# A change to a kernel

A Trainium2 kernel in raw Bass. Each change is traced through the code before it is run; then its result is given, and at the end why.

## The inputs

The reference program's inputs, by name, type and shape:

~~~text
x: float32 [8, 256, 128]
ctx_1024: float32 [8, 256, 128]
mask_BxS2_bf1: bool [8, 256]
L0_xattn_w_q: float32 [128, 128]
L0_xattn_w_k: float32 [128, 128]
L0_xattn_w_v: float32 [128, 128]
L0_xattn_w_o: float32 [128, 128]
L0_ffn_w_gate: int32 [384, 128]
L0_ffn_w_up: int32 [384, 128]
L0_ffn_w_down: int32 [128, 384]
~~~

## The kernel

This version passes the check below. Parts that the changes do not touch are left out, as marked.

~~~python
from contextlib import ExitStack
import concourse.bass as bass
from concourse import mybir
F32 = mybir.dt.float32
BF16 = mybir.dt.bfloat16
I32 = mybir.dt.int32
U8 = mybir.dt.uint8
ALU = mybir.AluOpType
ACT = mybir.ActivationFunctionType
AX = mybir.AxisListType
P = 128
HEADS = 16
DK = 8
PARTS = 3
PRODUCTS = 6
Q_GROUPS = ((2, 1, 3), (1, 4, 2), (0, 1, 1))
K_GROUPS = ((0, 1, 3), (3, 2, 2), (4, 1, 1))
SPREAD = DK * PRODUCTS
MASK_ROW = SPREAD
SHIFT_ROW = MASK_ROW + 1
MAX_ROWS = MASK_ROW + 1
ROWS = SHIFT_ROW + 2
HALF_ROWS = 64
RING = 16
LANES = 4
QUADS = HEADS // LANES
VCOLS = 32
V_RING = 4
WEIGHT_SCALE = 1.0 / 127.0
EPS = 1e-5
ONES_PAIR = 1.0 + 0x3F80 / 2.0**23
def build(nc, x, ctxT, mask, wkq_in, wvo_in, wff_in, out):
    _, B, TT, D = x.shape
    S = TT * P
    HALF = HEADS // 2
    CH = 3
    LAST = B - 1
    SCALE = float(DK) ** -0.5
    with ExitStack() as ctx:
        def sb(name, shape, dt):
            return ctx.enter_context(nc.sbuf_tensor(name, shape, dt))
        def bank(name):
            return ctx.enter_context(nc.psum_tensor(name, [P, 512], F32))
        def sem(name):
            return ctx.enter_context(nc.semaphore(name))
        score_bank = [bank(f"score_bank{i}") for i in range(2)]
        max_bank = [bank(f"max_bank{i}") for i in range(2)]
        pv_bank, post_bank, ffn_bank, prep_bank = (bank(f"{n}_bank") for n in ("pv", "post", "ffn", "prep"))
        k_rows = [nc.dram_tensor(f"k_rows{b}", [SPREAD, HEADS * S], BF16, kind="Internal") for b in range(B)]
        q_rows = [nc.dram_tensor(f"q_rows{b}", [SPREAD, HEADS * S], BF16, kind="Internal") for b in range(B)]
        ident = sb("ident", [P, P], F32)
        ident_bf = sb("ident_bf", [P, P], BF16)
        minus_half = sb("minus_half", [P, B * TT], F32)
# ... lines 54 to 60 left out
        x_all = sb("x_all", [P, B, TT, D], F32)
# ... lines 62 to 64 left out
        q_ops = [sb(f"q_ops{i}", [P, HEADS, S], BF16) for i in range(2)]
        k_ops = [sb(f"k_ops{i}", [P, HEADS, S], BF16) for i in range(2)]
        v_ops = [sb(f"v_ops{i}", [P, TT, HEADS // 2, 2, VCOLS], F32) for i in range(V_RING)]
        kq_f = sb("kq_f", [P, 2 * S], F32)
        kq_rest = sb("kq_rest", [P, 2 * S], F32)
        kq_parts = sb("kq_parts", [P, 2, PARTS, 2 * S], BF16)
# ... lines 71 to 92 left out
        hidden = sb("hidden", [P, 2, CH, S], F32)
        x_in = [sem(f"x_in{i}") for i in range(3)]
        ctx_in = [sem(f"ctx_in{i}") for i in range(4)]
        wkq_loaded, wvo_loaded, wff_loaded, mask_loaded = (sem(f"{w}_loaded") for w in ("wkq", "wvo", "wff", "mask"))
        k_bounced = [sem(f"k_bounced{b}") for b in range(B)]
        q_bounced = [sem(f"q_bounced{b}") for b in range(B)]
        k_spread = [sem(f"k_spread{b}") for b in range(B)]
        q_spread = [sem(f"q_spread{b}") for b in range(B)]
        k_half, q_half = ([sem(f"{n}_half{g}") for g in range(2)] for n in "kq")
        shift_spread = [[sem(f"shift_spread{b}_{g}") for g in range(2)] for b in range(B)]
        stored = sem("stored")
        ident_zero, ident_ready, consts_ready = sem("ident_zero"), sem("ident_ready"), sem("consts_ready")
        q_filled, k_filled = [sem(f"q_filled{i}") for i in range(2)], [sem(f"k_filled{i}") for i in range(2)]
        v_zero, v_filled = sem("v_zero"), sem("v_filled")
        v_zero23, v_filled23 = sem("v_zero23"), sem("v_filled23")
        mask_sub, mask_ready = sem("mask_sub"), sem("mask_ready")
        table_loaded, wff_ready = sem("table_loaded"), sem("wff_ready")
        k_proj, q_proj, kq_proj, v_proj = sem("k_proj"), sem("q_proj"), sem("kq_proj"), sem("v_proj")
# ... lines 111 to 116 left out
        k_part1, k_part2, q_part1, q_part2 = (sem(n) for n in ("k_part1", "k_part2", "q_part1", "q_part2"))
        kq_copied = sem("kq_copied")
        xn1_t_ready, xn2_t_ready, attn_t_ready = sem("xn1_t_ready"), sem("xn2_t_ready"), sem("attn_t_ready")
        v_ready, max_t_ready, tanh_ready = sem("v_ready"), sem("max_t_ready"), sem("tanh_ready")
# ... lines 121 to 123 left out
        k_rest, k0_part3, q_rest, q0_part3 = (sem(n) for n in ("k_rest", "k0_part3", "q_rest", "q0_part3"))
# ... lines 125 to 132 left out
        block = ctx.enter_context(nc.Block())
        def rows(ops, b, n):
            first = HALF_ROWS * (b % 2)
            return ops[(b // 2) % 2][first:first + n]
        def x_wait(eng, b):
            eng.wait_ge(x_in[min(b, 2)], 16)
        def ctx_wait(eng, b):
            eng.wait_ge(ctx_in[(0, 1, 2, 2, 3, 3, 3, 3)[b]], 16)
        def from_dram(eng, b, side):
            dram, ops, wrote, landed = ((q_rows, q_ops, q_bounced, q_spread), (k_rows, k_ops, k_bounced, k_spread))[side]
            eng.wait_ge(wrote[b], 16 * PARTS)
            if b >= 4:
                eng.wait_ge(scores_ready, HEADS * (b - 3))
            eng.dma_start(rows(ops, b, SPREAD).rearrange("r h s -> r (h s)"), dram[b].ap()).then_inc(landed[b], 16)
        def half_from_dram(eng, side, g):
            dram, ops, landed = ((q_rows, q_ops, q_half), (k_rows, k_ops, k_half))[side]
            eng.dma_start(rows(ops, 0, SPREAD)[:, HALF * g:HALF * (g + 1)].rearrange("r h s -> r (h s)"),
                          dram[0].ap()[:, HALF * S * g:HALF * S * (g + 1)]).then_inc(landed[g], 16)
        def spread_mask(eng, b):
            first = HALF_ROWS * (b % 2) + MASK_ROW
            eng.dma_start(k_ops[(b // 2) % 2][first:first + 1],
                          mask_bias[b:b + 1, :].rearrange("o (n s) -> o n s", n=1).broadcast_to([1, HEADS, S]))\
                .then_inc(k_spread[b], 16)
        @block.sync
        def _(sp):
            def to_dram(b, side, part):
                dram, groups, landed = ((q_rows, Q_GROUPS, q_bounced), (k_rows, K_GROUPS, k_bounced))[side]
                first, stride, n = groups[part]
                of = kq_parts[:, b % 2, part, S * (1 - side):S * (2 - side)]
                to = dram[b].ap()
                row = HEADS * S
                sp.dma_start(bass.AP(to.tensor, first * DK * row, [(S, P), (stride * DK * row, n), (1, S)]),
                             bass.AP(of.tensor, of.offset, [of.ap[0], (0, n), of.ap[1]])).then_inc(landed[b], 16)
            def spread_shift(b, g):
                first = HALF_ROWS * (b % 2) + SHIFT_ROW
                sp.wait_ge(max_t_ready, 2 * b + g + 1)
                sp.dma_start(q_ops[(b // 2) % 2][first:first + 2, HALF * g:HALF * (g + 1)], max_t[g][:, :])\
                    .then_inc(shift_spread[b][g], 16)
            def store(b):
                sp.wait_ge(y_done, b + 1)
                sp.dma_start(out[:, b], y[:, b]).then_inc(stored, 16)
            sp.dma_start(ctx_all[:, 0], ctxT[:, 0]).then_inc(ctx_in[0], 16)
            sp.dma_start(x_all[:, 0], x[:, 0]).then_inc(x_in[0], 16)
            sp.dma_start(x_all[:, 1], x[:, 1]).then_inc(x_in[1], 16)
            sp.dma_start(ctx_all[:, 1], ctxT[:, 1]).then_inc(ctx_in[1], 16)
            sp.dma_start(x_all[:, 2:B], x[:, 2:B]).then_inc(x_in[2], 16)
            for part, done in enumerate((k_part1, k_part2, k0_part3)):
                sp.wait_ge(done, 1)
                to_dram(0, 1, part)
            for part, done in enumerate((q_part1, q_part2, q0_part3)):
                sp.wait_ge(done, 1)
                to_dram(0, 0, part)
            sp.wait_ge(q_filled[0], 1)
            sp.wait_ge(q_bounced[0], 16 * PARTS)
            for g in range(2):
                half_from_dram(sp, 0, g)
            sp.dma_start(ctx_all[:, 2:4], ctxT[:, 2:4]).then_inc(ctx_in[2], 16)
            for part, done in enumerate((k_part1, k_part2, k1_part3)):
                sp.wait_ge(done, 1 if part == 2 else 2)
                to_dram(1, 1, part)
            for part, done in enumerate((q_part1, q_part2, q1_part3)):
                sp.wait_ge(done, 1 if part == 2 else 2)
                to_dram(1, 0, part)
            sp.wait_ge(k_filled[0], 1)
            from_dram(sp, 1, 1)
            spread_mask(sp, 1)
            from_dram(sp, 1, 0)
            sp.dma_start(wff_int[:, :, :], wff_in).then_inc(wff_loaded, 16)
            spread_shift(0, 0)
            sp.dma_start(ctx_all[:, 4:B], ctxT[:, 4:B]).then_inc(ctx_in[3], 16)
            for b in range(B):
                spread_shift(b, 1)
                if b + 2 < B:
                    for side in (1, 0):
                        for part, done in enumerate((part1_done, part2_done, part3_done)):
                            sp.wait_ge(done, b + 1)
                            to_dram(b + 2, side, part)
                if b >= 3:
                    store(b - 3)
                if b + 2 < B:
                    if b == 0:
                        sp.wait_ge(k_filled[1], 1)
                        sp.wait_ge(q_filled[1], 1)
                    from_dram(sp, b + 2, 1)
                    spread_mask(sp, b + 2)
# ... lines 218 to 227 left out
        def _(pe):
            def scores(b, k, t):
                n = HEADS * b + k
                if t == 0:
                    if k % HALF == 0:
                        pe.wait_ge(shift_spread[b][k // HALF], 16)
                    if n >= 2:
                        pe.wait_ge(probs_ready, n - 1)
                mm = pe.matmul(score_bank[k % 2][:, t * S:(t + 1) * S], rows(k_ops, b, ROWS)[:, k, t * P:(t + 1) * P],
                               rows(q_ops, b, ROWS)[:, k, :], start=True, stop=True)
                if t == TT - 1:
                    mm.then_inc(scores_ready, 1)
            def max_scores(b, k, t):
                n = HEADS * b + k
                if t == 0:
                    if b == 0 and k % HALF == 0:
                        pe.wait_ge(k_spread[0], 16)
                        pe.wait_ge(k_half[k // HALF], 16)
                        pe.wait_ge(q_half[k // HALF], 16)
                    elif k == 0:
                        pe.wait_ge(k_spread[b], 32)
                        pe.wait_ge(q_spread[b], 16)
# ... lines 250 to 254 left out
                if t == TT - 1:
                    mm.then_inc(max_scores_ready, 1)
            def turn_xn1(b, to):
                pe.wait_ge(xn1_done, b + 1)
                for t in range(TT):
                    mm = pe.transpose(to[:, t * P:(t + 1) * P], xn1[:, t], ident[:, :])
                mm.then_inc(xn1_turned, 1)
            def project_k(b, to):
                ctx_wait(pe, b)
                return pe.matmul(to, wkq[:, 0], ctx_all[:, b], start=True, stop=True)
            def project_q(b, to):
                pe.wait_ge(xn1_t_ready, b + 1)
                return pe.matmul(to, wkq[:, 1], xn1_t[:, :], start=True, stop=True)
            def project_v(b, to):
                for t in range(TT):
                    mm = pe.matmul(to[:, t * P:(t + 1) * P], ctx_all[:, b, t * P:(t + 1) * P], wvo[:, 0],
                                   start=True, stop=True)
                mm.then_inc(v_proj, 1)
            def turn_max(b, g, to):
                pe.wait_ge(max_part2, 2 * b + g + 1)
                turned = to[:, :].bitcast(BF16)
                for t in range(TT):
                    mm = pe.transpose(turned[0:2 * HALF, t * P:(t + 1) * P],
                                      max_parts[:, g, t].rearrange("p i h -> p (i h)"), ident_bf[:, :])
                mm.then_inc(max_turned, 1)
            def times_v(b, quad):
                pe.wait_ge(probs_ready, HEADS * b + LANES * (quad + 1))
                if quad == 0:
                    pe.wait_ge(v_ready, b + 1)
                    if b:
                        pe.wait_ge(pv_copied, b)
                g, s = quad // 2, quad % 2
                for t in range(TT):
                    for lane in range(LANES):
                        mm = pe.matmul(pv_bank[VCOLS * lane:VCOLS * (lane + 1), g * S:(g + 1) * S],
                                       v_ops[b % V_RING][:, t, LANES * g + lane, s],
                                       probs[:, (LANES * quad + lane) % RING, t],
                                       start=quad == 0 and t == 0, stop=quad == QUADS - 1 and t == TT - 1,
                                       skip_group_check=True)
                mm.then_inc(pv_done, 1)
# ... lines 295 to 305 left out
            def turn_attn(b):
                pe.wait_ge(attn_done, b + 1)
                for t in range(TT):
                    mm = pe.transpose(post_bank[:, t * P:(t + 1) * P],
                                      attn[:, t].rearrange("p g l s d -> p (g l s d)"), ident[:, :])
                mm.then_inc(attn_turned, 1)
            def project_attn(b):
                pe.wait_ge(attn_t_ready, b + 1)
                for t in range(TT):
                    mm = pe.matmul(post_bank[:, t * P:(t + 1) * P], attn_t[:, t * P:(t + 1) * P], wvo[:, 1],
                                   start=True, stop=True)
                mm.then_inc(attn_proj, 1)
            def turn_xn2(b):
                pe.wait_ge(xn2_done, b + 1)
                for t in range(TT):
                    mm = pe.transpose(post_bank[:, t * P:(t + 1) * P], xn2[:, t], ident[:, :])
                mm.then_inc(xn2_turned, 1)
# ... lines 323 to 325 left out
            def project_up(b, c, to):
                pe.matmul(to[:, S:2 * S], wff[:, 2 * c + 1], xn2_t[:, :], start=True, stop=True).then_inc(gate_up, 1)
            def project_gate_up(b, c, to):
                project_gate(b, c, to)
                project_up(b, c, to)
            def project_down(b, t, to):
                pe.wait_ge(hidden_done, CH * (b + 1))
                for c in range(CH):
                    mm = pe.matmul(to[:, t * P:(t + 1) * P], hidden[:, b % 2, c, t * P:(t + 1) * P], wff[:, 2 * CH + c],
                                   start=c == 0, stop=c == CH - 1)
                if t == TT - 1:
                    mm.then_inc(down_done, 1)
# ... lines 338 to 345 left out
            def both(b, k):
                for n in (k, k + 1):
                    for t in range(TT):
                        scores(b, n, t)
                        if b < LAST:
                            max_scores(b + 1, n, t)
            def keep_warm(n, to):
                for _ in range(n):
                    pe.matmul(to[:, 0:P], ident_bf[:, :], ident_bf[:, :], start=True, stop=True)
            def max_head(b, k):
                for t in range(TT):
                    max_scores(b, k, t)
            pe.wait_ge(ident_ready, 2)
            keep_warm(18, pv_bank)
            pe.wait_ge(wkq_loaded, 16)
            project_k(0, score_bank[0][:, 0:S]).then_inc(k_proj, 1)
            project_k(1, max_bank[0][:, 0:S]).then_inc(k_proj, 1)
            keep_warm(16, pv_bank)
            turn_xn1(0, score_bank[1])
            keep_warm(6, pv_bank)
            project_q(0, ffn_bank[:, 0:S]).then_inc(q_proj, 1)
            pe.wait_ge(wvo_loaded, 16)
            project_v(0, post_bank)
            turn_xn1(1, prep_bank)
            keep_warm(6, pv_bank)
            project_q(1, score_bank[1][:, 0:S]).then_inc(q_proj, 1)
            pe.wait_ge(v_ready, 1)
            project_v(1, post_bank)
            keep_warm(40, pv_bank)
            pe.wait_ge(k_rest, 2)
            for k in range(HEADS):
                max_head(0, k)
                keep_warm(4, pv_bank)
                if k == 3:
                    turn_xn1(2, prep_bank)
                if k == 6:
                    pe.wait_ge(xn1_t_ready, 3)
                    project_k(2, prep_bank[:, 0:S])
                    project_q(2, prep_bank[:, S:2 * S]).then_inc(kq_proj, 1)
                if k == 9:
                    pe.wait_ge(v_ready, 2)
                    turn_max(0, 0, post_bank)
                if k == 11:
                    pe.wait_ge(kq_copied, 1)
                    turn_xn1(3, prep_bank)
                if k == 14:
                    pe.wait_ge(xn1_t_ready, 4)
                    project_k(3, prep_bank[:, 0:S])
                    project_q(3, prep_bank[:, S:2 * S]).then_inc(kq_proj, 1)
            pe.wait_ge(q_rest, 2)
            for b in range(LAST):
                prep = 1 <= b < B - 3
                both(b, 0)
                if b >= 2:
                    turn_xn2(b - 2)
                if b == 0:
                    pe.wait_ge(kq_copied, 2)
                elif b + 2 < B:
                    pe.wait_ge(v_ready, b + 3)
                else:
                    pe.wait_ge(max_t_ready, 2 * b + 1)
                turn_max(b, 1, prep_bank)
                if b >= 1:
                    times_v(b - 1, 3)
                both(b, 2)
                if b == 0:
                    pe.wait_ge(max_t_ready, 2)
                    project_v(2, prep_bank)
                if prep:
                    pe.wait_ge(max_t_ready, 2 * b + 2)
                    turn_xn1(b + 3, prep_bank)
                if b >= 3:
                    project_down(b - 3, 0, ffn_bank)
                    project_down(b - 3, 1, ffn_bank)
                both(b, 4)
                if b >= 1:
                    turn_pv(b - 1)
                if b >= 2:
                    if b >= 3:
                        pe.wait_ge(y_done, b - 2)
                    else:
                        pe.wait_ge(wff_ready, 1)
                    project_gate_up(b - 2, 0, ffn_bank)
                both(b, 6)
                if prep:
                    pe.wait_ge(xn1_t_ready, b + 4)
                    project_k(b + 3, prep_bank[:, 0:S])
                    project_q(b + 3, prep_bank[:, S:2 * S]).then_inc(kq_proj, 1)
                if b >= 1:
                    turn_attn(b - 1)
                both(b, 8)
                times_v(b, 0)
                if b == 0:
                    pe.wait_ge(v_ready, 3)
                elif prep:
                    pe.wait_ge(kq_copied, b + 2)
                else:
                    pe.wait_ge(max_t_ready, 2 * b + 2)
                turn_max(b + 1, 0, prep_bank)
                if b >= 1:
                    project_attn(b - 1)
                both(b, 10)
                if b >= 2:
                    pe.wait_ge(hidden_done, CH * (b - 2) + 1)
                    project_gate_up(b - 2, 1, ffn_bank)
                both(b, 12)
                times_v(b, 1)
# ... lines 453 to 471 left out
            turn_attn(b - 1)
            pe.wait_ge(max_done, HEADS * B)
            project_gate_up(b - 2, 0, max_bank[0])
            both(b, 6)
# ... lines 476 to 499 left out
            project_down(b - 2, 1, prep_bank)
            pe.wait_ge(probs_ready, HEADS * B)
            turn_xn2(b)
            project_gate_up(b, 0, score_bank[0])
# ... lines 504 to 511 left out
        def _(act):
            def exp(b, k):
                n = HEADS * b + k
                if k % LANES == 0 and n >= RING:
                    act.wait_ge(pv_done, n // LANES - RING // LANES + 1)
                act.wait_ge(scores_ready, n + 1)
                act.activation(probs[:, k % RING].rearrange("p t s -> p (t s)"), score_bank[k % 2][:, :], ACT.Exp,
                               scale=SCALE).then_inc(probs_ready, 1)
# ... lines 520 to 531 left out
            def copy_attn_t(b):
                act.wait_ge(attn_turned, b + 1)
                if b:
                    act.wait_ge(attn_proj, b)
                act.activation(attn_t[:, :], post_bank[:, 0:S], ACT.Copy).then_inc(attn_t_ready, 1)
            def copy_xn1_t(b, of):
                act.wait_ge(xn1_turned, b + 1)
                if b:
                    if b <= 2:
                        act.wait_ge(q_proj, b)
                    else:
                        act.wait_ge(kq_proj, b - 2)
                act.activation(xn1_t[:, :], of[:, 0:S], ACT.Copy).then_inc(xn1_t_ready, 1)
            def copy_xn2_t(b):
                act.wait_ge(xn2_turned, b + 1)
                if b:
                    act.wait_ge(gate_up, CH * b)
                act.activation(xn2_t[:, :], post_bank[:, 0:S], ACT.Copy).then_inc(xn2_t_ready, 1)
            def copy_kq(b):
                act.wait_ge(kq_proj, b - 1)
                if b > 2:
                    act.wait_ge(rest_done, b - 2)
                act.activation(kq_f[:, :], prep_bank[:, :], ACT.Copy).then_inc(kq_copied, 1)
            def part1(b, part, proj, of, lo, done):
                act.wait_ge(proj, b + 1)
                act.activation(kq_parts[:, b, part, lo:lo + S], of, ACT.Copy).then_inc(done, 1)
            def place_v(b, of):
                act.wait_ge(v_proj, b + 1)
                if b < 2:
                    act.wait_ge(v_filled, b + 1)
                elif b < V_RING:
                    act.wait_ge(v_filled23, b - 1)
                else:
                    act.wait_ge(pv_done, QUADS * (b - V_RING + 1))
                to = v_ops[b % V_RING][:, :, :, :, :]
                act.activation(bass.AP(to.tensor, to.offset, [to.ap[0], (2 * VCOLS, TT * HEADS // 2), (VCOLS + DK, 2),
                                                              (1, DK)]),
                               of[:, 0:TT * D].rearrange("p (n s d) -> p n s d", s=2, d=DK), ACT.Copy)\
                    .then_inc(v_ready, 1)
            def fill_v(i):
                to = v_ops[i][:, :, :, :, :]
                act.activation(to.rearrange("p t n s c -> p (t n s c)"),
                               ident[:, 0:1].broadcast_to([P, TT * HEADS * VCOLS]), ACT.Copy, scale=0.0)\
                    .then_inc(v_zero23, 1)
                act.wait_ge(v_zero23, i - 1)
                act.activation(bass.AP(to.tensor, to.offset + 2 * DK, [to.ap[0], (2 * VCOLS, TT * HEADS // 2),
                                                                       (VCOLS + 1, 2)]),
                               ident[:, 0:1].rearrange("p (a b) -> p a b", a=1).broadcast_to([P, TT * HEADS // 2, 2]),
                               ACT.Copy, bias=1.0, scale=0.0).then_inc(v_filled23, 1)
            def gate_tanh(b, c, of):
                n = CH * b + c
                act.wait_ge(gate_up, n + 1)
                if n >= 2:
                    act.wait_ge(gated_done, n - 1)
                act.activation(tanh[:, n % 2], of[:, 0:S], ACT.Tanh, scale=0.5 * WEIGHT_SCALE).then_inc(tanh_ready, 1)
# ... lines 587 to 591 left out
            act.activation(k_ops[1][:, :, :].rearrange("p h s -> p (h s)").bitcast(F32),
                           ident[:, 0:1].broadcast_to([P, HEADS * S // 2]), ACT.Copy, bias=ONES_PAIR, scale=0.0)\
                .then_inc(k_filled[1], 1)
            part1(0, 0, k_proj, score_bank[0][:, 0:S], 0, k_part1)
            part1(0, 1, k_rest, kq_rest[:, 0:S], 0, k_part2)
            part1(1, 0, k_proj, max_bank[0][:, 0:S], 0, k_part1)
            copy_xn1_t(0, score_bank[1])
            part1(0, 0, q_proj, ffn_bank[:, 0:S], S, q_part1)
            part1(1, 1, k_rest, kq_f[:, 0:S], 0, k_part2)
            part1(0, 1, q_rest, kq_rest[:, S:2 * S], S, q_part2)
            act.wait_ge(mask_ready, 1)
            act.wait_ge(k_filled[0], 1)
            spread_mask(act, 0)
            act.wait_ge(k_bounced[0], 16 * PARTS)
            for g in range(2):
                half_from_dram(act, 1, g)
            place_v(0, post_bank)
            copy_xn1_t(1, prep_bank)
            part1(1, 0, q_proj, score_bank[1][:, 0:S], S, q_part1)
            part1(1, 1, q_rest, kq_f[:, S:2 * S], S, q_part2)
            place_v(1, post_bank)
            fill_v(2)
            fill_v(3)
            copy_xn1_t(2, prep_bank)
            copy_kq(2)
            copy_max_t(0, 0, post_bank)
            copy_xn1_t(3, prep_bank)
            act.wait_ge(wff_loaded, 16)
            act.activation(wff[:, :, :], wff_int[:, :, :], ACT.Copy).then_inc(wff_ready, 1)
            copy_kq(3)
            for b in range(LAST):
# ... lines 623 to 629 left out
                if b >= 1:
                    copy_pv(b - 1)
                else:
                    place_v(2, prep_bank)
                exp(b, 4)
                exp(b, 5)
                if 1 <= b < B - 3:
                    copy_xn1_t(b + 3, prep_bank)
                if b >= 2:
                    gate_tanh(b - 2, 0, ffn_bank)
                exp(b, 6)
                exp(b, 7)
                if 1 <= b < B - 3:
                    copy_kq(b + 3)
                if b >= 1:
                    copy_attn_t(b - 1)
                exp(b, 8)
                exp(b, 9)
                copy_max_t(b + 1, 0, prep_bank)
                exp(b, 10)
                exp(b, 11)
# ... lines 651 to 691 left out
        def _(dve):
            def head_max(b, k):
                dve.wait_ge(max_scores_ready, HEADS * b + k + 1)
                dve.tensor_reduce(neg_max[:, b % 2, :, k], max_bank[k % 2][:, :].rearrange("p (t s) -> p t s", t=TT),
                                  AX.X, ALU.max, negate=True).then_inc(max_done, 1)
            def parts_of_max(b, g):
                of = neg_max[:, b % 2, :, HALF * g:HALF * (g + 1)]
                dve.wait_ge(max_done, HEADS * b + HALF * (g + 1))
                dve.tensor_copy(max_parts[:, g, :, 0], of).then_inc(max_part1, 1)
                dve.wait_ge(max_part1, 2 * b + g + 1)
                dve.tensor_tensor(max_parts[:, g, :, 1], of, max_parts[:, g, :, 0], ALU.subtract)\
                    .then_inc(max_part2, 1)
            def stats_of_x(b):
                x_wait(dve, b)
                for t in range(TT):
                    ins = dve.bn_stats(stats1[:, b, t], x_all[:, b, t])
                ins.then_inc(stats1_done, 1)
            def moments_of_x(b):
                dve.wait_ge(stats1_done, b + 1)
                for t in range(TT):
                    ins = dve.bn_aggr(moments1[:, b, t], stats1[:, b, t])
                ins.then_inc(moments1_done, 1)
            def eps_of_x(b):
                dve.wait_ge(moments1_done, b + 1)
                dve.tensor_scalar(var1[:, TT * b:TT * (b + 1)], moments1[:, b, :, 1], EPS, None, ALU.add)\
                    .then_inc(var1_done, 1)
            def normalise_x(b):
                dve.wait_ge(rstd1_done, b + 1)
                if b:
                    dve.wait_ge(xn1_turned, b)
                for t in range(TT):
                    n = TT * b + t
                    ins = dve.tensor_scalar(xn1[:, t], x_all[:, b, t], moments1[:, b, t, 0:1], rstd1[:, n:n + 1],
                                            ALU.subtract, ALU.mult)
                ins.then_inc(xn1_done, 1)
            def rest(b, part1, of, to, lo, done):
                dve.wait_ge(part1, b + 1)
                dve.tensor_tensor(to[:, lo:lo + S], of, kq_parts[:, b, 0, lo:lo + S], ALU.subtract).then_inc(done, 1)
            def part3(part2, lo, done):
                dve.wait_ge(part2, 1)
                dve.tensor_tensor(kq_parts[:, 0, 2, lo:lo + S], kq_rest[:, lo:lo + S], kq_parts[:, 0, 1, lo:lo + S],
                                  ALU.subtract).then_inc(done, 1)
            def reciprocals(b):
                dve.wait_ge(pv_turned, b + 1)
                turned = post_bank[:, :].rearrange("p (n c) -> p n c", c=VCOLS)
                dve.reciprocal(recip[:, :, :], turned[:, :, 2 * DK:2 * DK + 2]).then_inc(recip_done, 1)
            def normalise(b):
                dve.wait_ge(recip_done, b + 1)
# ... lines 740 to 764 left out
            def hide(b, c, of):
                n = CH * b + c
                dve.wait_ge(tanh_ready, n + 1)
                dve.scalar_tensor_tensor(out=gated[:, n % 2], in0=tanh[:, n % 2], scalar=1.0, in1=of[:, 0:S],
                                         op0=ALU.add, op1=ALU.mult).then_inc(gated_done, 1)
                dve.wait_ge(gated_done, n + 1)
                dve.tensor_tensor(hidden[:, b % 2, c], of[:, S:2 * S], gated[:, n % 2], ALU.mult).then_inc(hidden_done, 1)
# ... lines 772 to 776 left out
            def normalise_x1(b):
                dve.wait_ge(rstd2_done, b + 1)
                dve.wait_ge(xn2_turned, b)
                for t in range(TT):
                    ins = dve.tensor_scalar(xn2[:, t], x1[:, b, t], moments2[:, t, 0:1], rstd2[:, t:t + 1],
                                            ALU.subtract, ALU.mult)
                ins.then_inc(xn2_done, 1)
            def fill_q(i):
                dve.memset(q_ops[i][:, :, :].rearrange("p h s -> p (h s)").bitcast(F32), ONES_PAIR)\
                    .then_inc(q_filled[i], 1)
            fill_q(0)
            fill_q(1)
            stats_of_x(0)
            moments_of_x(0)
            eps_of_x(0)
            rest(0, k_part1, score_bank[0][:, 0:S], kq_rest, 0, k_rest)
            part3(k_part2, 0, k0_part3)
            normalise_x(0)
            stats_of_x(1)
            moments_of_x(1)
            eps_of_x(1)
            rest(1, k_part1, max_bank[0][:, 0:S], kq_f, 0, k_rest)
            dve.wait_ge(mask_loaded, 16)
            dve.tensor_scalar(mask_f[:, :], mask_u8[:, :], -1.0, 3e38, ALU.add, ALU.mult).then_inc(mask_sub, 1)
            normalise_x(1)
            rest(0, q_part1, ffn_bank[:, 0:S], kq_rest, S, q_rest)
            dve.wait_ge(mask_sub, 1)
            dve.tensor_scalar(mask_bias[:, :], mask_f[:, :], 1e3, None, ALU.mult).then_inc(mask_ready, 1)
            part3(q_part2, S, q0_part3)
            stats_of_x(2)
            moments_of_x(2)
            eps_of_x(2)
            rest(1, q_part1, score_bank[1][:, 0:S], kq_f, S, q_rest)
            stats_of_x(3)
            moments_of_x(3)
            eps_of_x(3)
            for k in range(HEADS):
                head_max(0, k)
                if k == HALF - 1:
                    parts_of_max(0, 0)
            parts_of_max(0, 1)
            for b in range(LAST):
# ... lines 819 to 832 left out
                head_max(b + 1, 7)
                if b >= 2:
                    hide(b - 2, 0, ffn_bank)
                if b < 2:
                    for c in range(2 * b + 4, 2 * b + 6):
                        stats_of_x(c)
                        moments_of_x(c)
                        eps_of_x(c)
                head_max(b + 1, 8)
                head_max(b + 1, 9)
                if b >= 1:
# ... lines 844 to 890 left out
        def _(pool):
            def root_of_x(b):
                pool.wait_ge(var1_done, b + 1)
                pool.tensor_tensor(rstd1[:, TT * b:TT * (b + 1)], var1[:, TT * b:TT * (b + 1)],
                                   minus_half[:, TT * b:TT * (b + 1)], ALU.pow).then_inc(rstd1_done, 1)
            def normalise_x(b):
                pool.wait_ge(rstd1_done, b + 1)
                pool.wait_ge(xn1_turned, b)
                for t in range(TT):
                    n = TT * b + t
                    ins = pool.tensor_scalar(xn1[:, t], x_all[:, b, t], moments1[:, b, t, 0:1], rstd1[:, n:n + 1],
                                             ALU.subtract, ALU.mult)
                ins.then_inc(xn1_done, 1)
            def part3_of_1(part2, lo, done):
                pool.wait_ge(part2, 2)
                pool.tensor_tensor(kq_parts[:, 1, 2, lo:lo + S], kq_f[:, lo:lo + S], kq_parts[:, 1, 1, lo:lo + S],
                                   ALU.subtract).then_inc(done, 1)
            def split_kq(b):
                pool.wait_ge(kq_copied, b - 1)
                pool.wait_ge(k_bounced[b - 2], 16 * PARTS)
                pool.wait_ge(q_bounced[b - 2], 16 * PARTS)
                pool.tensor_copy(kq_parts[:, b % 2, 0], kq_f[:, :]).then_inc(part1_done, 1)
                pool.wait_ge(part1_done, b - 1)
                pool.tensor_tensor(kq_rest[:, :], kq_f[:, :], kq_parts[:, b % 2, 0], ALU.subtract)\
                    .then_inc(rest_done, 1)
                pool.wait_ge(rest_done, b - 1)
                pool.tensor_copy(kq_parts[:, b % 2, 1], kq_rest[:, :]).then_inc(part2_done, 1)
            def part3_kq(b):
                pool.wait_ge(part2_done, b - 1)
                pool.tensor_tensor(kq_parts[:, b % 2, 2], kq_rest[:, :], kq_parts[:, b % 2, 1], ALU.subtract)\
                    .then_inc(part3_done, 1)
            def parts_of_max(b, g):
                of = neg_max[:, b % 2, :, HALF * g:HALF * (g + 1)]
                pool.wait_ge(max_done, HEADS * b + HALF * (g + 1))
                pool.tensor_copy(max_parts[:, g, :, 0], of).then_inc(max_part1, 1)
                pool.wait_ge(max_part1, 2 * b + g + 1)
                pool.tensor_tensor(max_parts[:, g, :, 1], of, max_parts[:, g, :, 0], ALU.subtract)\
                    .then_inc(max_part2, 1)
            def root_of_x1(b):
                pool.wait_ge(var2_done, b + 1)
                pool.tensor_tensor(rstd2[:, :], var2[:, :], minus_half[:, 0:TT], ALU.pow).then_inc(rstd2_done, 1)
# ... lines 932 to 939 left out
            def fill_v(i):
                to = v_ops[i][:, :, :, :, :]
                pool.memset(to, 0.0).then_inc(v_zero, 1)
                pool.wait_ge(v_zero, i + 1)
                pool.memset(bass.AP(to.tensor, to.offset + 2 * DK, [to.ap[0], (2 * VCOLS, TT * HEADS // 2),
                                                                    (VCOLS + 1, 2)]), 1.0).then_inc(v_filled, 1)
# ... lines 946 to 949 left out
            for m in (ident, ident_bf):
                pool.affine_select(out=m[:, :], in_=m[:, :], compare_op=ALU.not_equal, fill=1.0, base=0,
                                   pattern=[[-1, P]], channel_multiplier=1).then_inc(ident_ready, 1)
            pool.memset(k_ops[0][:, :, :].rearrange("p h s -> p (h s)").bitcast(F32), ONES_PAIR)\
                .then_inc(k_filled[0], 1)
            pool.wait_ge(consts_ready, 1)
            fill_v(0)
            fill_v(1)
            root_of_x(0)
            root_of_x(1)
            part3_of_1(k_part2, 0, k1_part3)
            part3_of_1(q_part2, S, q1_part3)
            root_of_x(2)
            normalise_x(2)
            root_of_x(3)
            normalise_x(3)
            split_kq(2)
            part3_kq(2)
            for b in range(LAST):
                if 1 <= b < B - 3:
                    normalise_x(b + 3)
                if b == 0:
                    split_kq(3)
                    part3_kq(3)
                parts_of_max(b + 1, 0)
                if 1 <= b < B - 3:
                    split_kq(b + 3)
                    part3_kq(b + 3)
                if b + 4 < B:
                    root_of_x(b + 4)
                if b >= 1:
                    root_of_x1(b - 1)
                    normalise_x1(b - 1)
# ... lines 983 to 985 left out
INPUTS = ("x", "ctxT", "mask", "w_kq", "w_vo", "w_ff")
def kernel(x, ctx_1024, mask_BxS2_bf1, L0_xattn_w_q, L0_xattn_w_k, L0_xattn_w_v, L0_xattn_w_o, L0_ffn_w_gate,
# ... lines 988 to 1013 left out
    aps = [nc.dram_tensor(name, arrays[name].shape, mybir.dt.from_np(arrays[name].dtype), kind="ExternalInput").ap()
           for name in INPUTS]
    out = nc.dram_tensor("out", by_row.shape, F32, kind="ExternalOutput").ap()
# ... lines 1017 to 1020 left out
~~~

## The check

Each version is built for the chip and then run in the instruction-level simulator with its race detector on. The run must end, and the outputs must be finite and agree with the reference within bounds. A version can fail by a data race, a semaphore race, a deadlock, NaN or inf, wrong values, a read of memory that it has not written, or a refusal by the build. The simulator fills memory that was never written with NaN and refuses most reads of bytes that still belong to an earlier tile. The race detector takes semaphore waits and drains, with what follows from them, as order. Queue order serves between TensorE's matmuls and transposes, except in the row-tile case below; on another engine it does not order a compute instruction's write after an earlier compute instruction's read, whatever the distance. It also counts as data races, when nothing orders them, two engines on one PSUM bank and 32-partition quadrant, reads included; two matmuls from different row tiles of one tiling mode into one bank and quadrant; and two Pool instructions in which different Q7 cores both read or both write the same 16 partitions, the cores being counted from each operand's start partition. A wait on an engine's compute instruction covers its earlier compute instructions. Most reads of SBUF or PSUM bytes last written under another tensor's name are refused, padding included.

## Change 1, to the kernel above

~~~diff
--- before.py
+++ after.py
@@ -46,8 +46,8 @@
         score_bank = [bank(f"score_bank{i}") for i in range(2)]
         max_bank = [bank(f"max_bank{i}") for i in range(2)]
         pv_bank, post_bank, ffn_bank, prep_bank = (bank(f"{n}_bank") for n in ("pv", "post", "ffn", "prep"))
-        k_rows = [nc.dram_tensor(f"k_rows{b}", [SPREAD, HEADS * S], BF16, kind="Internal") for b in range(B)]
-        q_rows = [nc.dram_tensor(f"q_rows{b}", [SPREAD, HEADS * S], BF16, kind="Internal") for b in range(B)]
+        k_rows = {b: nc.dram_tensor(f"k_rows{b}", [SPREAD, HEADS * S], BF16, kind="Internal") for b in range(1, B)}
+        q_rows = {b: nc.dram_tensor(f"q_rows{b}", [SPREAD, HEADS * S], BF16, kind="Internal") for b in range(1, B)}
         ident = sb("ident", [P, P], F32)
         ident_bf = sb("ident_bf", [P, P], BF16)
         minus_half = sb("minus_half", [P, B * TT], F32)
@@ -94,11 +94,11 @@
         x_in = [sem(f"x_in{i}") for i in range(3)]
         ctx_in = [sem(f"ctx_in{i}") for i in range(4)]
         wkq_loaded, wvo_loaded, wff_loaded, mask_loaded = (sem(f"{w}_loaded") for w in ("wkq", "wvo", "wff", "mask"))
-        k_bounced = [sem(f"k_bounced{b}") for b in range(B)]
-        q_bounced = [sem(f"q_bounced{b}") for b in range(B)]
+        k_bounced = {b: sem(f"k_bounced{b}") for b in range(1, B)}
+        q_bounced = {b: sem(f"q_bounced{b}") for b in range(1, B)}
         k_spread = [sem(f"k_spread{b}") for b in range(B)]
         q_spread = [sem(f"q_spread{b}") for b in range(B)]
-        k_half, q_half = ([sem(f"{n}_half{g}") for g in range(2)] for n in "kq")
+        k_direct, q_direct = sem("k_direct"), sem("q_direct")
         shift_spread = [[sem(f"shift_spread{b}_{g}") for g in range(2)] for b in range(B)]
         stored = sem("stored")
         ident_zero, ident_ready, consts_ready = sem("ident_zero"), sem("ident_ready"), sem("consts_ready")
@@ -144,10 +144,12 @@
             if b >= 4:
                 eng.wait_ge(scores_ready, HEADS * (b - 3))
             eng.dma_start(rows(ops, b, SPREAD).rearrange("r h s -> r (h s)"), dram[b].ap()).then_inc(landed[b], 16)
-        def half_from_dram(eng, side, g):
-            dram, ops, landed = ((q_rows, q_ops, q_half), (k_rows, k_ops, k_half))[side]
-            eng.dma_start(rows(ops, 0, SPREAD)[:, HALF * g:HALF * (g + 1)].rearrange("r h s -> r (h s)"),
-                          dram[0].ap()[:, HALF * S * g:HALF * S * (g + 1)]).then_inc(landed[g], 16)
+        def spread_part(eng, side, part, n):
+            ops, groups, landed = ((q_ops, Q_GROUPS, q_direct), (k_ops, K_GROUPS, k_direct))[side]
+            first, stride, _ = groups[part]
+            row = DK * (first + stride * n)
+            eng.dma_start(rows(ops, 0, SPREAD)[row:row + DK], kq_parts[:, 0, part, S * (1 - side):S * (2 - side)])\
+                .then_inc(landed, 16)
         def spread_mask(eng, b):
             first = HALF_ROWS * (b % 2) + MASK_ROW
             eng.dma_start(k_ops[(b // 2) % 2][first:first + 1],
@@ -171,21 +173,24 @@
             def store(b):
                 sp.wait_ge(y_done, b + 1)
                 sp.dma_start(out[:, b], y[:, b]).then_inc(stored, 16)
+            sp.dma_start(x_all[:, 0], x[:, 0]).then_inc(x_in[0], 16)
             sp.dma_start(ctx_all[:, 0], ctxT[:, 0]).then_inc(ctx_in[0], 16)
-            sp.dma_start(x_all[:, 0], x[:, 0]).then_inc(x_in[0], 16)
             sp.dma_start(x_all[:, 1], x[:, 1]).then_inc(x_in[1], 16)
             sp.dma_start(ctx_all[:, 1], ctxT[:, 1]).then_inc(ctx_in[1], 16)
             sp.dma_start(x_all[:, 2:B], x[:, 2:B]).then_inc(x_in[2], 16)
+            sp.wait_ge(k_filled[0], 1)
             for part, done in enumerate((k_part1, k_part2, k0_part3)):
                 sp.wait_ge(done, 1)
-                to_dram(0, 1, part)
-            for part, done in enumerate((q_part1, q_part2, q0_part3)):
-                sp.wait_ge(done, 1)
-                to_dram(0, 0, part)
+                for n in range(K_GROUPS[part][2]):
+                    spread_part(sp, 1, part, n)
             sp.wait_ge(q_filled[0], 1)
-            sp.wait_ge(q_bounced[0], 16 * PARTS)
-            for g in range(2):
-                half_from_dram(sp, 0, g)
+            sp.wait_ge(q_part1, 1)
+            spread_part(sp, 0, 0, 0)
+            spread_part(sp, 0, 0, 1)
+            sp.wait_ge(q_part2, 1)
+            spread_part(sp, 0, 1, 0)
+            sp.wait_ge(q0_part3, 1)
+            spread_part(sp, 0, 2, 0)
             sp.dma_start(ctx_all[:, 2:4], ctxT[:, 2:4]).then_inc(ctx_in[2], 16)
             for part, done in enumerate((k_part1, k_part2, k1_part3)):
                 sp.wait_ge(done, 1 if part == 2 else 2)
@@ -193,8 +198,8 @@
             for part, done in enumerate((q_part1, q_part2, q1_part3)):
                 sp.wait_ge(done, 1 if part == 2 else 2)
                 to_dram(1, 0, part)
-            sp.wait_ge(k_filled[0], 1)
             from_dram(sp, 1, 1)
+            sp.wait_ge(mask_ready, 1)
             spread_mask(sp, 1)
             from_dram(sp, 1, 0)
             sp.dma_start(wff_int[:, :, :], wff_in).then_inc(wff_loaded, 16)
@@ -240,10 +245,10 @@
             def max_scores(b, k, t):
                 n = HEADS * b + k
                 if t == 0:
-                    if b == 0 and k % HALF == 0:
+                    if b == 0 and k == 0:
                         pe.wait_ge(k_spread[0], 16)
-                        pe.wait_ge(k_half[k // HALF], 16)
-                        pe.wait_ge(q_half[k // HALF], 16)
+                        pe.wait_ge(k_direct, 16 * PRODUCTS)
+                        pe.wait_ge(q_direct, 16 * PRODUCTS)
                     elif k == 0:
                         pe.wait_ge(k_spread[b], 32)
                         pe.wait_ge(q_spread[b], 16)
@@ -359,43 +364,44 @@
             keep_warm(18, pv_bank)
             pe.wait_ge(wkq_loaded, 16)
             project_k(0, score_bank[0][:, 0:S]).then_inc(k_proj, 1)
+            turn_xn1(0, score_bank[1])
             project_k(1, max_bank[0][:, 0:S]).then_inc(k_proj, 1)
-            keep_warm(16, pv_bank)
-            turn_xn1(0, score_bank[1])
-            keep_warm(6, pv_bank)
             project_q(0, ffn_bank[:, 0:S]).then_inc(q_proj, 1)
             pe.wait_ge(wvo_loaded, 16)
             project_v(0, post_bank)
             turn_xn1(1, prep_bank)
             keep_warm(6, pv_bank)
             project_q(1, score_bank[1][:, 0:S]).then_inc(q_proj, 1)
-            pe.wait_ge(v_ready, 1)
-            project_v(1, post_bank)
             keep_warm(40, pv_bank)
             pe.wait_ge(k_rest, 2)
             for k in range(HEADS):
                 max_head(0, k)
                 keep_warm(4, pv_bank)
-                if k == 3:
+                if k == 1:
+                    pe.wait_ge(v_ready, 1)
+                    project_v(1, post_bank)
+                if k == 4:
                     turn_xn1(2, prep_bank)
-                if k == 6:
+                if k == 8:
                     pe.wait_ge(xn1_t_ready, 3)
                     project_k(2, prep_bank[:, 0:S])
                     project_q(2, prep_bank[:, S:2 * S]).then_inc(kq_proj, 1)
-                if k == 9:
+                if k == 10:
                     pe.wait_ge(v_ready, 2)
                     turn_max(0, 0, post_bank)
                 if k == 11:
                     pe.wait_ge(kq_copied, 1)
                     turn_xn1(3, prep_bank)
-                if k == 14:
+                if k == 15:
                     pe.wait_ge(xn1_t_ready, 4)
                     project_k(3, prep_bank[:, 0:S])
                     project_q(3, prep_bank[:, S:2 * S]).then_inc(kq_proj, 1)
             pe.wait_ge(q_rest, 2)
             for b in range(LAST):
-                prep = 1 <= b < B - 3
+                prep = b < B - 4
                 both(b, 0)
+                if b == 0:
+                    keep_warm(8, post_bank)
                 if b >= 2:
                     turn_xn2(b - 2)
                 if b == 0:
@@ -409,15 +415,20 @@
                     times_v(b - 1, 3)
                 both(b, 2)
                 if b == 0:
+                    keep_warm(4, post_bank)
                     pe.wait_ge(max_t_ready, 2)
                     project_v(2, prep_bank)
-                if prep:
+                elif prep:
                     pe.wait_ge(max_t_ready, 2 * b + 2)
-                    turn_xn1(b + 3, prep_bank)
+                    turn_xn1(b + 4, prep_bank)
                 if b >= 3:
                     project_down(b - 3, 0, ffn_bank)
                     project_down(b - 3, 1, ffn_bank)
                 both(b, 4)
+                if b == 0:
+                    keep_warm(4, post_bank)
+                    pe.wait_ge(v_ready, 3)
+                    turn_xn1(4, prep_bank)
                 if b >= 1:
                     turn_pv(b - 1)
                 if b >= 2:
@@ -428,23 +439,23 @@
                     project_gate_up(b - 2, 0, ffn_bank)
                 both(b, 6)
                 if prep:
-                    pe.wait_ge(xn1_t_ready, b + 4)
-                    project_k(b + 3, prep_bank[:, 0:S])
-                    project_q(b + 3, prep_bank[:, S:2 * S]).then_inc(kq_proj, 1)
+                    pe.wait_ge(xn1_t_ready, b + 5)
+                    project_k(b + 4, prep_bank[:, 0:S])
+                    project_q(b + 4, prep_bank[:, S:2 * S]).then_inc(kq_proj, 1)
                 if b >= 1:
                     turn_attn(b - 1)
                 both(b, 8)
                 times_v(b, 0)
-                if b == 0:
-                    pe.wait_ge(v_ready, 3)
-                elif prep:
-                    pe.wait_ge(kq_copied, b + 2)
+                if prep:
+                    pe.wait_ge(kq_copied, b + 3)
                 else:
                     pe.wait_ge(max_t_ready, 2 * b + 2)
                 turn_max(b + 1, 0, prep_bank)
                 if b >= 1:
                     project_attn(b - 1)
                 both(b, 10)
+                if b == 0:
+                    keep_warm(8, post_bank)
                 if b >= 2:
                     pe.wait_ge(hidden_done, CH * (b - 2) + 1)
                     project_gate_up(b - 2, 1, ffn_bank)
@@ -597,18 +608,20 @@
             part1(1, 0, k_proj, max_bank[0][:, 0:S], 0, k_part1)
             copy_xn1_t(0, score_bank[1])
             part1(0, 0, q_proj, ffn_bank[:, 0:S], S, q_part1)
+            part1(0, 1, q_rest, kq_rest[:, S:2 * S], S, q_part2)
+            act.wait_ge(q_filled[0], 1)
+            act.wait_ge(q_part1, 1)
+            spread_part(act, 0, 0, 2)
+            act.wait_ge(q_part2, 1)
+            spread_part(act, 0, 1, 1)
+            copy_xn1_t(1, prep_bank)
             part1(1, 1, k_rest, kq_f[:, 0:S], 0, k_part2)
-            part1(0, 1, q_rest, kq_rest[:, S:2 * S], S, q_part2)
             act.wait_ge(mask_ready, 1)
             act.wait_ge(k_filled[0], 1)
             spread_mask(act, 0)
-            act.wait_ge(k_bounced[0], 16 * PARTS)
-            for g in range(2):
-                half_from_dram(act, 1, g)
-            place_v(0, post_bank)
-            copy_xn1_t(1, prep_bank)
             part1(1, 0, q_proj, score_bank[1][:, 0:S], S, q_part1)
             part1(1, 1, q_rest, kq_f[:, S:2 * S], S, q_part2)
+            place_v(0, post_bank)
             place_v(1, post_bank)
             fill_v(2)
             fill_v(3)
@@ -633,14 +646,14 @@
                     place_v(2, prep_bank)
                 exp(b, 4)
                 exp(b, 5)
-                if 1 <= b < B - 3:
-                    copy_xn1_t(b + 3, prep_bank)
+                if b < B - 4:
+                    copy_xn1_t(b + 4, prep_bank)
                 if b >= 2:
                     gate_tanh(b - 2, 0, ffn_bank)
                 exp(b, 6)
                 exp(b, 7)
-                if 1 <= b < B - 3:
-                    copy_kq(b + 3)
+                if b < B - 4:
+                    copy_kq(b + 4)
                 if b >= 1:
                     copy_attn_t(b - 1)
                 exp(b, 8)
@@ -781,28 +794,24 @@
                     ins = dve.tensor_scalar(xn2[:, t], x1[:, b, t], moments2[:, t, 0:1], rstd2[:, t:t + 1],
                                             ALU.subtract, ALU.mult)
                 ins.then_inc(xn2_done, 1)
-            def fill_q(i):
-                dve.memset(q_ops[i][:, :, :].rearrange("p h s -> p (h s)").bitcast(F32), ONES_PAIR)\
-                    .then_inc(q_filled[i], 1)
-            fill_q(0)
-            fill_q(1)
+            dve.memset(q_ops[0][:, :, :].rearrange("p h s -> p (h s)").bitcast(F32), ONES_PAIR).then_inc(q_filled[0], 1)
             stats_of_x(0)
             moments_of_x(0)
             eps_of_x(0)
             rest(0, k_part1, score_bank[0][:, 0:S], kq_rest, 0, k_rest)
+            normalise_x(0)
             part3(k_part2, 0, k0_part3)
-            normalise_x(0)
             stats_of_x(1)
             moments_of_x(1)
             eps_of_x(1)
+            rest(0, q_part1, ffn_bank[:, 0:S], kq_rest, S, q_rest)
+            normalise_x(1)
+            part3(q_part2, S, q0_part3)
             rest(1, k_part1, max_bank[0][:, 0:S], kq_f, 0, k_rest)
             dve.wait_ge(mask_loaded, 16)
             dve.tensor_scalar(mask_f[:, :], mask_u8[:, :], -1.0, 3e38, ALU.add, ALU.mult).then_inc(mask_sub, 1)
-            normalise_x(1)
-            rest(0, q_part1, ffn_bank[:, 0:S], kq_rest, S, q_rest)
             dve.wait_ge(mask_sub, 1)
             dve.tensor_scalar(mask_bias[:, :], mask_f[:, :], 1e3, None, ALU.mult).then_inc(mask_ready, 1)
-            part3(q_part2, S, q0_part3)
             stats_of_x(2)
             moments_of_x(2)
             eps_of_x(2)
@@ -810,6 +819,9 @@
             stats_of_x(3)
             moments_of_x(3)
             eps_of_x(3)
+            stats_of_x(4)
+            moments_of_x(4)
+            eps_of_x(4)
             for k in range(HEADS):
                 head_max(0, k)
                 if k == HALF - 1:
@@ -833,11 +845,10 @@
                 head_max(b + 1, 7)
                 if b >= 2:
                     hide(b - 2, 0, ffn_bank)
-                if b < 2:
-                    for c in range(2 * b + 4, 2 * b + 6):
-                        stats_of_x(c)
-                        moments_of_x(c)
-                        eps_of_x(c)
+                if b < B - 5:
+                    stats_of_x(b + 5)
+                    moments_of_x(b + 5)
+                    eps_of_x(b + 5)
                 head_max(b + 1, 8)
                 head_max(b + 1, 9)
                 if b >= 1:
@@ -907,8 +918,12 @@
                                    ALU.subtract).then_inc(done, 1)
             def split_kq(b):
                 pool.wait_ge(kq_copied, b - 1)
-                pool.wait_ge(k_bounced[b - 2], 16 * PARTS)
-                pool.wait_ge(q_bounced[b - 2], 16 * PARTS)
+                if b == 2:
+                    pool.wait_ge(k_direct, 16 * PRODUCTS)
+                    pool.wait_ge(q_direct, 16 * PRODUCTS)
+                else:
+                    pool.wait_ge(k_bounced[b - 2], 16 * PARTS)
+                    pool.wait_ge(q_bounced[b - 2], 16 * PARTS)
                 pool.tensor_copy(kq_parts[:, b % 2, 0], kq_f[:, :]).then_inc(part1_done, 1)
                 pool.wait_ge(part1_done, b - 1)
                 pool.tensor_tensor(kq_rest[:, :], kq_f[:, :], kq_parts[:, b % 2, 0], ALU.subtract)\
@@ -954,29 +969,32 @@
                 .then_inc(k_filled[0], 1)
             pool.wait_ge(consts_ready, 1)
             fill_v(0)
+            root_of_x(0)
+            pool.memset(q_ops[1][:, :, :].rearrange("p h s -> p (h s)").bitcast(F32), ONES_PAIR).then_inc(q_filled[1], 1)
+            root_of_x(1)
             fill_v(1)
-            root_of_x(0)
-            root_of_x(1)
             part3_of_1(k_part2, 0, k1_part3)
+            root_of_x(2)
             part3_of_1(q_part2, S, q1_part3)
-            root_of_x(2)
             normalise_x(2)
             root_of_x(3)
             normalise_x(3)
+            root_of_x(4)
             split_kq(2)
             part3_kq(2)
+            normalise_x(4)
             for b in range(LAST):
-                if 1 <= b < B - 3:
-                    normalise_x(b + 3)
                 if b == 0:
                     split_kq(3)
                     part3_kq(3)
+                elif b < B - 4:
+                    normalise_x(b + 4)
                 parts_of_max(b + 1, 0)
-                if 1 <= b < B - 3:
-                    split_kq(b + 3)
-                    part3_kq(b + 3)
-                if b + 4 < B:
-                    root_of_x(b + 4)
+                if b < B - 4:
+                    split_kq(b + 4)
+                    part3_kq(b + 4)
+                if b < B - 5:
+                    root_of_x(b + 5)
                 if b >= 1:
                     root_of_x1(b - 1)
                     normalise_x1(b - 1)
~~~

### Trace

1. Diff inventory, in order.
- `k_rows`, `q_rows`, `k_bounced`, `q_bounced` become dicts for 1..B-1. `k_half`, `q_half` give way to `k_direct`, `q_direct`.
- `half_from_dram` is replaced by `spread_part`, SBUF `kq_parts[:, 0, part]` to 8 rows of `k_ops[0]` or `q_ops[0]`.
- SP: x before ctx; six direct K and four direct Q DMAs; a `mask_ready` wait; `k_filled[0]` awaited earlier.
- PE: batch 0 waits; prologue order; `project_v(1)` at k=1; other k slots; `prep = b < B - 4`, batch b+4; `keep_warm` on `post_bank`.
- ACT: reordered, two Q DMAs, copies for b+4.
- DVE: reordered, `fill_q(1)` gone, statistics of batch 4 early and b+5 in the loop.
- Pool: `q_ops[1]` fill, `split_kq(2)` waits on the direct semaphores, `normalise_x(4)` early, `split_kq(b + 4)`.

2. Do the direct DMAs put the right bytes in place? `to_dram` sent partition p to offset p*S inside a group of DK rows of 16*S, so row p//16, head p%16. The new destination is [8,16,S] and the source [128,S]; walked in order, p = 16r+h, the same. `spread_shift` pairs [2,8,S] with [16,S] likewise. Rows for K: 0,8,16; 24,40; 32. For Q: 16,24,32; 8,40; 0. All 48 are covered once per side, and partitions sit only in dim 0.

3. Do the counts reach the waits? K: 3+2+1 = 6 on SP. Q: SP sends (0,0),(0,1),(1,0),(2,0), ACT (0,2),(1,1), again 6. PE and Pool wait for 16*6 = 96, the total. The Trainium skill's DMA page warns that a partial count on a shared semaphore proves nothing; only the full total is used.

4. Are the sources and destination fills ordered? SP waits `k_filled[0]` and each `done`; it waits `q_filled[0]` before Q. ACT waits `q_filled[0]`, `q_part1` and `q_part2` explicitly, its own writes included. `spread_mask(sp, 1)` reads `mask_bias`, covered by the new `sp.wait_ge(mask_ready, 1)`. `q_ops[1]`, now filled by Pool, is covered by SP's `q_filled[1]` wait at b=0 before `from_dram(2)`.

5. Does a dict lookup with key 0 remain? `to_dram` and `from_dram` get 1 and b+2 upwards; `split_kq(2)` branches away and `split_kq(3)` uses key 1. None is printed.

6. Prologue cycle? PE `turn_xn1(0)` needs DVE `normalise_x(0)`, behind `rest(0, k_part1)`, which needs only ACT's first part and `project_k(0)`. ACT then awaits `k_proj` 2, issued after that turn. ACT `q_rest` 1 needs DVE `rest(0, q_part1)`, ahead of `normalise_x(1)`; `q_part1` 1 is already issued. `normalise_x(1)` needs Pool `root_of_x(1)`, behind only fills and `root_of_x(0)`. ACT `k_rest` 2 needs DVE `rest(1, k_part1)`, behind `part3(q_part2)`, already fed. `mask_ready` then follows. Every edge points backwards.

7. Prologue PSUM. `max_bank[0]` is reread by DVE later than before, but PE waits `k_rest` 2 before `max_head(0, 0)`. `score_bank` reuse by `scores` follows `q_rest` 2 and `k_rest` 2. `post_bank`: `project_v(1)` at k=1 waits `v_ready` 1; `turn_max(0, 0)` at k=10 waits `v_ready` 2. `prep_bank`: the turn at k=4 follows `project_q(1)`, which waited for `xn1_t_ready` 2; k=8, 11 and 15 wait 3, `kq_copied` 1 and 4.

8. Can `keep_warm(8, post_bank)` meet ACT's read of `turn_max(0, 0)`? Before it, `scores(0, 0, 0)` waits `shift_spread[0][0]`, whose DMA SP issues after `max_t_ready` 1. `copy_max_t` is partly left out, but that count stands for its output being ready. No other reader of `post_bank` appears at b=0; `turn_pv(0)` writes it in b=1 by TensorE queue order.

9. `prep_bank` at b=0: `turn_max(0, 1)` after `kq_copied` 2; `project_v(2)` after `max_t_ready` 2; `turn_xn1(4)` after `v_ready` 3; `project_k(4)` after `xn1_t_ready` 5; `turn_max(1, 0)` after `kq_copied` 3. At b=1 the last is 4, the copies of 2..5. With eight batches b=3 asks for 6; b=4 takes the `max_t_ready` 10 arm. Each read closes before the next write.

10. Does `copy_xn1_t(4)` overwrite `xn1_t` too early? It waits `kq_proj` 2, raised at k=15. Batch 7 waits 5, raised for batch 6. `xn1` itself: `normalise_x(4)` waits `xn1_turned` 4, from k=11; `normalise_x(5)` waits 5, from b=0.

11. Pool writes after reads need real waits. `split_kq(4)` writes `kq_rest`, which `part3_kq(3)` read on the same engine; `k_bounced[2]` does not cover that read. `pool.wait_ge(part1_done, 3)` sits between, on Pool's own later copy, so the earlier read is covered. The same line covers `split_kq(3)`. `copy_kq(2)` overwrites `kq_f`, read by `part3_of_1`: both reads still precede `normalise_x(2)`, which `turn_xn1(2)` waits for before `kq_proj` 1. `copy_kq(4)` waits `rest_done` 2. This suspicion ends covered.

12. `split_kq(2)` overwrites `kq_parts[:, 0]` and `kq_rest` of batch 0. `k_direct` and `q_direct` at 96 include DMAs issued after `k0_part3` and `q0_part3`, so the DVE reads and the ACT reads behind `k_part2` and `q_part2` are behind them too.

13. Loop cycle? Pool at b=0: `split_kq(3)` needs `kq_copied` 2 (ACT, after `rest_done` 1, Pool's earlier work); `parts_of_max(1, 0)` needs `max_done` 24; `split_kq(4)` needs `kq_copied` 3, after exp(0,7), and `k_bounced[2]`, `q_bounced[2]` from SP at b=0. PE's `turn_max(1, 0)` needs only the parts. `root_of_x(5)` gets `var1_done` 6 from DVE at b=0. b=1: `normalise_x(5)` heads Pool's trip, before `max_done` 40 is asked. Last, `root_of_x(7)` at b=2 feeds `normalise_x(7)` at b=3. No closed ring.

14. Left out: the rest of `max_scores`, `copy_max_t`, and the PE and Pool tails; no verdict rests on them. Storage is not enlarged. The riskiest new access is `split_kq(4)` overwriting `kq_rest` one trip earlier, closed by `pool.wait_ge(part1_done, b - 1)`; next is `keep_warm` on `post_bank`, closed by the `shift_spread` wait. No fault was found, so a clean run is expected.

Verdict before the run: it passes the check (chance of passing: 86 in 100).

### Result

The version passed the check. It also gave the right result on a Trainium2 chip.

## Why change 1 passed

A near version failed with a data race:

~~~text
RaceCondition: Single-core race (core 0)
READ(kq_parts) without proper synchronization with prior op WRITE(kq_parts) which is Activation instruction #11, but this READ is only synchronized with Activation instructions through #10. The current op is SDMA packets on HWDGE queue of Activation (qActDynamicHW) engines 0,1,2,3,4,5,6,7 (#4 on engine 0).
Prior Instruction I-1972 : ACT Activation wait:S[q_rest]>=1 out=[dt.bfloat16@kq_parts_set+768:[[3072, 128], [1, 256]]] in=[dt.float32@kq_rest_set+256:[[512, 128], [1, 256]], 0, 1, 0] func=ActivationFunctionType.Copy  update:S[q_part2]++1
[cut]
~~~

From that version to this one:

~~~diff
--- before.py
+++ after.py
@@ -611,5 +611,7 @@
             part1(0, 1, q_rest, kq_rest[:, S:2 * S], S, q_part2)
             act.wait_ge(q_filled[0], 1)
+            act.wait_ge(q_part1, 1)
             spread_part(act, 0, 0, 2)
+            act.wait_ge(q_part2, 1)
             spread_part(act, 0, 1, 1)
             copy_xn1_t(1, prep_bank)
~~~

The place that could most easily have broken is the new pair of DMAs that ACT itself issues from `kq_parts`. ACT writes batch 0's second Q part with `part1(0, 1, q_rest, kq_rest[:, S:2 * S], S, q_part2)`, and shortly afterwards `spread_part(act, 0, 1, 1)` reads the same bytes by DMA. The two stand in order on one engine, but issue order is not completion: the DMA may read before the activation's write has landed. `act.wait_ge(q_part2, 1)` orders them.

The near version lacks that line, and its message names the pair. I-1972, Activation instruction #11, writes `kq_parts_set+768` and increments `q_part2`. A DMA on the Activation queue reads `kq_parts` while synchronized only through #10. Offset 768 is part 1's Q half (512 + 256), and engines 0 to 7 fit the eight-row destination.

The other added line, `act.wait_ge(q_part1, 1)`, is not what the message turns on. I-1972 waits for `q_rest`, raised by a DVE subtraction that waits for `q_part1`; that likely explains "through #10".

The rule comes from the message and the check's statement that semaphore waits count as order. The Trainium skill's page on DMA asks for a completion wait where one DMA reads another's output; this pair starts from an ACT write. The passing version was also right on the chip; the near version on a chip is not run.

The trace in hindsight. Step 4 decided it: it names ACT's explicit waits on `q_part1` and `q_part2`, "its own writes included". Step 14 ranked `split_kq(4)` riskiest; the near run points to step 4's pair instead.

Two steps contain false words. Step 6: `root_of_x(1)` is "behind only fills and `root_of_x(0)`"; Pool also runs two `affine_select` instructions and `pool.wait_ge(consts_ready, 1)` first. Step 13: "`turn_max(1, 0)` needs only the parts"; at b=0 PE also waits `kq_copied` 3 just before it, as step 9 says. Neither closes a ring.

Steps 8 and 9 rest partly on left-out lines (`copy_max_t`, `turn_pv`, the loop's tail), so step 14's "no verdict rests on them" is too strong. The pass settles those doubts for this version.

To carry over. When a change makes a compute engine issue a DMA that reads what that engine has just written, look for a wait that covers the write, or an explicit drain, between the two, since their order on the queue does not supply it.
